# A change to a kernel

A Trainium2 kernel in raw Bass. Each change is traced through the code before it is run; then its result is given, and at the end why.

## The inputs

From the reference program:

~~~python
kernel_name = 'mk_seq_postln_d1_jaxref_r4_3f31a7'
_drawn_inputs = setup_inputs
def setup_inputs(seed: int=0):
    np.random.seed(seed)
    _w = jnp.asarray
    def _L0_attn_setup():
        import math
        import jax, jax.numpy as jnp
        import numpy as np
        NUM_HEADS = 32
        HIDDEN = 1024
        HEAD_DIM = HIDDEN // NUM_HEADS
        NEG_INF = -1e+30
        def _alibi_slopes(n: int) -> jnp.ndarray:
            cp2 = 2 ** math.floor(math.log2(n))
            base = 2.0 ** (-2.0 ** (-(math.log2(cp2) - 3)))
            slopes = base ** np.arange(1, cp2 + 1, dtype=np.float64)
            if cp2 != n:
                extra_base = 2.0 ** (-2.0 ** (-(math.log2(2 * cp2) - 3)))
                rem = min(cp2, n - cp2)
                extra = extra_base ** np.arange(1, 1 + 2 * rem, 2, dtype=np.float64)
                slopes = np.concatenate([slopes, extra])
            return jnp.asarray(slopes, dtype=jnp.float32)
        key = jax.random.key(seed)
        k1, k2, k3 = jax.random.split(key, 3)
        B, S = (2, 512)
        hidden_states = jax.random.normal(k1, (B, S, HIDDEN), dtype=jnp.float32)
        Wqkv = jax.random.normal(k2, (HIDDEN, NUM_HEADS * HEAD_DIM + 2 * HEAD_DIM), dtype=jnp.float32) * 0.02
        Wo = jax.random.normal(k3, (HIDDEN, HIDDEN), dtype=jnp.float32) * 0.02
        return {'hidden_states': hidden_states, 'Wqkv': Wqkv, 'Wo': Wo}
    _L0_attn_in = _L0_attn_setup()
    def _L0_ffn_setup():
        import jax, jax.numpy as jnp
        import numpy as np
        GROUP_SIZE = 128
        QMAX = 7.0
        QMIN = -8.0
        def quantize_dequantize(w):
            out_f, in_f = w.shape
            wg = w.reshape(out_f, in_f // GROUP_SIZE, GROUP_SIZE)
            absmax = jnp.max(jnp.abs(wg), axis=-1, keepdims=True)
            scale = absmax / QMAX
            safe_scale = jnp.where(scale > 0, scale, 1.0)
            q = jnp.clip(jnp.round(wg / safe_scale), QMIN, QMAX)
            wq = q * scale
            return wq.reshape(out_f, in_f)
        key = jax.random.key(seed)
        k1, k2, k3 = jax.random.split(key, 3)
        B, S, D_IN, D_OUT = (4, 512, 1024, 1024)
        x = jax.random.normal(k1, (B, S, D_IN), dtype=jnp.float32)
        weight = jax.random.normal(k2, (D_OUT, D_IN), dtype=jnp.float32) * 0.02
        bias = jax.random.normal(k3, (D_OUT,), dtype=jnp.float32) * 0.02
        return {'x': x, 'weight': weight, 'bias': bias}
    _L0_ffn_in = _L0_ffn_setup()
    _d = {'L0_attn_hidden_states': _L0_attn_in['hidden_states'], 'L0_attn_Wqkv': _L0_attn_in['Wqkv'], 'L0_attn_Wo': _L0_attn_in['Wo'], 'L0_ffn_weight': _L0_ffn_in['weight'], 'L0_ffn_bias': _L0_ffn_in['bias']}
    _x0 = _d['L0_attn_hidden_states']
    _d['L0_attn_hidden_states'] = jax.random.normal(jax.random.fold_in(jax.random.key(seed), 1), (4, 1024, 1024), dtype=_x0.dtype)
    del _x0
    return _d
def setup_inputs(seed=0):
    import zlib
    import numpy as np
    out = dict(_drawn_inputs(seed))
    spreads = {}
    factors = {'L0_ffn_bias': 3.407}
    for name, (base, spread) in spreads.items():
        noise = np.random.default_rng([zlib.crc32(name.encode()), seed]).standard_normal(out[name].shape)
        drawn = base * np.exp(spread * noise) if base else spread * noise
        out[name] = jnp.asarray(drawn.astype(out[name].dtype))
    for name, factor in factors.items():
        out[name] = (out[name] * factor).astype(out[name].dtype)
    return out
~~~

## The kernel

This version passes the check below. Parts that the changes do not touch are left out, as marked.

~~~python
import concourse.bass as bass
from concourse import mybir
from contextlib import ExitStack
import numpy as np
P = 128
B, S, H = 4, 1024, 1024
NH, D = 32, 32
T = B * S
KT = H // P
HPG = P // D
NG = NH // HPG
CH = 512
NCH = T // CH
QKV = NH * D + 2 * D
# ... lines 15 to 17 left out
MASKED = -1e30
SPANS = 16
# ... lines 20 to 34 left out
    distance = np.where(rel <= 0, rel, MASKED).astype(np.float32)
# ... lines 36 to 39 left out
    slope = np.broadcast_to(sl[None, :], (P, NH)).astype(np.float32)
    return {"c_qscale": qscale, "c_distance": distance, "c_qrows": q_rows, "c_krows": k_rows,
            "c_ident": np.eye(P, dtype=np.float32), "c_slope": np.ascontiguousarray(slope)}
class Tally:
    def __init__(self, eng, name, first):
        self.eng, self.reg = eng, eng.alloc_register(name)
        eng.reg_mov(self.reg, first)
    def wait(self, sem, value, to_next):
        if isinstance(value, int):
            self.eng.wait_ge(sem, value)
        else:
            self.eng.wait_ge(sem, self.reg)
            self.eng.reg_add(self.reg, self.reg, to_next)
def raw(ap):
    return ap.bitcast(fp32)
def run_loop(eng, total, unroll, body):
    trips = (total - 1) // unroll
    with eng.Fori(0, trips) as i:
        for u in range(unroll):
            body(i * unroll + u, u, i)
    for t in range(trips * unroll, total):
        body(t, t % unroll, t // unroll)
def edge_loop(eng, total, body):
    for t in range(2):
        body(t, t, 0)
    with eng.Fori(1, total // 2 - 1) as i:
        for u in range(2):
            body(i * 2 + u, u, i)
    for t in range(total - 2, total):
        body(t, t % 2, t // 2)
# ... lines 70 to 72 left out
class Ring:
    def __init__(self, K, banks):
        self.K = K
        self.bank = [n % banks for n in range(K)]
        self.prev = []
        for n in range(K):
            before = [m for m in range(n) if self.bank[m] == self.bank[n]]
            last = [m - K for m in range(K) if self.bank[m] == self.bank[n]]
            self.prev.append(before[-1] if before else last[-1])
    def free(self, t, n):
        return t * self.K + (self.K + self.prev[n] + 1)
def layer(nc, x, wqkv, wo, wf, bias, qscale, distance, qrows, krows, ident_h, slope_h, out):
    def dram(name, shape, dt):
        return nc.dram_tensor(name, shape, dt, kind="Internal").ap()
    q_hi_d = dram("q_hi_d", [NG, P, T], fp32)
    q_lo_d = dram("q_lo_d", [NG, P, T], fp32)
    k_d = dram("k_d", [3 * D, T], fp32)
    v_d = dram("v_d", [P, T // P, D], fp32)
    att_d = dram("att_d", [NG, P, T], fp32)
    sums_d = dram("sums_d", [B * NG, HPG, S], fp32)
    recip_d = dram("recip_d", [B * NG, HPG, S], fp32)
    wo_d = dram("wo_d", [2, P, KT, H], fp32)
    wf_d = dram("wf_d", [2, P, KT, H], fp32)
    project(nc, x, wqkv, wo, wf, qscale, ident_h, q_hi_d, q_lo_d, k_d, v_d, wo_d, wf_d)
# ... lines 97 to 112 stand in the diff
    ctx = ExitStack()
    with ctx:
        def sb(name, shape, dt=fp32):
            return ctx.enter_context(nc.sbuf_tensor(name, shape, dt))
        def sem(name):
            return ctx.enter_context(nc.semaphore(name))
        wq_hi, wq_lo = sb("wq_hi", [P, KT, QKV], f32r), sb("wq_lo", [P, KT, QKV], f32r)
        x_in = sb("x_in", [P, SUB, H])
        xt_hi, xt_lo = sb("xt_hi", [P, 2, KT, CH], f32r), sb("xt_lo", [P, 2, KT, CH], f32r)
# ... lines 122 to 127 left out
        wo_hi, wo_lo = sb("wo_hi", [P, H], f32r), sb("wo_lo", [P, H], f32r)
        ident = sb("ident1", [P, P])
        qscale = sb("qscale", [P, NG])
        seven, credit = sb("seven", [P, KT]), sb("credit", [P, 6])
        top, low, absmax, scale, isz, safe, scale0, rest, inv, half_lo = (sb(f"quant{n}", [P, KT]) for n in range(10))
# ... lines 133 to 139 stand in the diff
        x_loaded = sem("x_loaded")
        tr_done, tr_hi, tr_free = sem("tr_done"), sem("tr_hi"), sem("tr_free")
        mm_done, mm_hi, mm_free = sem("mm_done"), sem("mm_hi"), sem("mm_free")
        q_stored = [sem(f"q_stored{n}") for n in range(2)]
        kv_stored, vt_ready = sem("kv_stored"), sem("vt_ready")
        w_loaded, wo_loaded = sem("w_loaded"), sem("wo_loaded")
        quant_steps = sem("quant_steps")
# ... lines 147 to 212 left out
        def _(pe):
            def product(t, u, c):
                pe.wait_ge(mm_free, mm_ring.free(t, c))
                cols = slice(NH * D, QKV) if c == 0 else slice((c - 1) * P, c * P)
                o = mm_ps[mm_ring.bank[c]][0:cols.stop - cols.start, :]
                for k in range(KT):
                    for n, (w, xt) in enumerate(((wq_hi, xt_hi), (wq_hi, xt_lo), (wq_lo, xt_hi))):
# ... lines 220 to 244 stand in the diff
                        for s in range(SUB):
                            done = nc.tensor.transpose(bank[:, s * D:(s + 1) * D], vt[:, s * P:(s + 1) * P], ident[0:D, 0:D])
                        done.then_inc(tr_done, 1)
                    if c == 3 and not last:
                        pe.wait_ge(x_loaded, t * 16 + 32)
# ... lines 250 to 253 left out
                    if c == 7:
                        pe.wait_ge(quant_steps, t * QSTEPS + QSTEPS)
                        for h in range(2):
                            pe.wait_ge(tr_free, tr_freed(t, TR_W + h) - 1 - h if last else KT + tr_ring.free(t, TR_W + h))
                            bank = tr_ps[tr_ring.bank[TR_W + h]]
                            for j in range(4):
# ... lines 260 to 266 stand in the diff
            for k in range(KT):
                act.wait_ge(tr_done, k + 1)
                nc.scalar.copy(xt_hi[:, 0, k, :], tr_ps[k % 4][:, :]).then_inc(tr_hi, 1)
            for k in range(KT):
                act.wait_ge(wq_in[k % 4], 16 * (k // 4 + 1))
                nc.scalar.copy(wq_hi[:, k, :], stage[:, k % 4, :]).then_inc(wq_hi_done, 1)
            def body(t, u, i):
# ... lines 274 to 300 left out
        def _(dve):
# ... lines 302 to 367 left out
            def fake_quantized(t):
                step, steps = quantizer(t, SCALE_STEPS + 2 * QUOT_STEPS)
                bc = scale[:, :, None].to_broadcast([P, KT, P])
                step(nc.vector.tensor_scalar(q, q, ROUND, ROUND, ALU.add, ALU.subtract))
                step(nc.vector.tensor_scalar(q, q, QMAX, QMIN, ALU.min, ALU.max))
                step(nc.vector.tensor_tensor(q, q, bc, ALU.mult))
                step(nc.vector.tensor_tensor(q, q, w, ALU.subtract))
# ... lines 375 to 381 stand in the diff
                                        ALU.subtract).then_inc(wo_lo_done, 1)
                for c in range(MM):
                    dve.wait_ge(mm_hi, t * MM + c + 1)
                    bank = mm_ps[mm_ring.bank[c]]
                    if c == 0:
                        dve.wait_ge(kv_stored, t * 64 + CREDIT)
                        nc.vector.tensor_tensor(k_lo[:, :], bank[0:D, :], raw(k_hi[:, :]), ALU.subtract).then_inc(mm_free, 1)
                    else:
                        dve.wait_ge(q_stored[(c - 1) % 2], t * (32 * QC // 2) + 32 * ((c - 1) // 2) + CREDIT)
# ... lines 391 to 397 stand in the diff
                    if 3 <= c <= 6 and not last:
                        for k in (2 * (c - 3), 2 * (c - 3) + 1):
# ... lines 400 to 410 stand in the diff
                        for h in range(2):
                            dve.wait_ge(tr_hi, t * (KT + 2) + (KT + h + 1 + (0 if last else KT)))
# ... lines 413 to 421 stand in the diff
    BPH = CH // P
    KR = 3 * D + 4 + SPANS
    SLOTS = 3
    SCB, MXB = 3, 3
    pieces = [(0, h, qb, 0, (qb + 1) * P) for h in range(HPG) for qb in range(BPH)]
# ... lines 427 to 478 left out
    add_list = [(t, x) for t in range(ITS) for x in pool_steps(t) if x[0] == "add"]
# ... lines 480 to 488 left out
    order, at = [], 0
    for step in plan:
        order.append([])
        for kind in step:
            if kind == "M":
                order[-1].append((1, ("piece", at)))
# ... lines 495 to 501 stand in the diff
    mx_use = {x: n for n, x in enumerate(mx_list)}
    assert len(mx_use) == len(mx_list) == ITS * (len(pieces) + HALF)
    sc_ring = Ring(SC, SCB)
    PR = 6
    PUTS = 16 * 2
    LOADS = 16 * (3 * HALF + 2)
    DIAG = [n for n, (c, i) in enumerate(units) if i >= BPH * c]
    assert sorted(cuts) == DIAG
    ctx = ExitStack()
    with ctx:
        def sb(name, shape, dt=fp32):
            return ctx.enter_context(nc.sbuf_tensor(name, shape, dt))
        def sem(name):
            return ctx.enter_context(nc.semaphore(name))
        q3 = [None, sb("q3_1", [P, HALF, HPG, CH], f32r)[:, :, :, :], None]
        for n, at in ((0, 0), (2, KT // 2)):
            q3[n] = w3[2][:, at:at + KT // 2, :].rearrange("p (c a) (x q) -> p c (a x) q", c=HALF, q=CH)
        k3 = [sb(f"k3_{n}", [P, S], f32r) for n in range(SLOTS)]
        v = [sb(f"v_{n}", [P, QB, D]) for n in range(SLOTS)]
        probs = sb("probs", [P, PR, HPG, CH])
        distance = sb("distance", [P, S])
        ident = sb("ident2", [P, P])
        slope = sb("slope", [P, NH])
        ones = sb("ones", [P, D])
        credit = sb("credit2", [P, 6])
        unused = sb("unused", [P, MXB, CH], bf16)
        mx = sb("mx", [P, 3 * BPH * HPG])
        mx1 = sb("mx1", [P, BPH * HPG])
# ... lines 530 to 539 stand in the diff
        mx_done, mx_free = sem("mx_done"), sem("mx_free")
        mx1_done = sem("mx1_done")
# ... lines 542 to 560 stand in the diff
            for row, half in ((3 * D + 2, mxt_hi), (3 * D + 3, mxt_lo)):
                sp.dma_start(raw(q3[u][row:row + 1, c, :, :]).rearrange("r h q -> r (h q)"), raw(half[:, c, :])).then_inc(neg_max[u][c], 16)
        def put_att(sp, t, c):
            b, g = t // NG, t % NG
            sp.wait_ge(att_done, t * HALF + (c + 1) + CREDIT)
            sp.wait_ge(sums_done, t * HALF + (c + 1))
            sp.dma_start(att_d[bass.ds(g, 1), :, bass.ds(b * S + c * CH, CH)].rearrange("g p q -> p (g q)"), att[:, c, :]).then_inc(att_stored[c], 16)
# ... lines 568 to 583 stand in the diff
            put_max(sp, 0, 0, 1)
            def body(t, u, i):
                first, last, before_last = (isinstance(t, int) and t == n for n in (0, ITS - 1, ITS - 2))
                if not first:
                    put_max(sp, t, u, 1)
                    sp.wait_ge(pv_done, block_done["V", NU - 1, t - 1])
                if not last and not before_last:
                    load(sp, t + 2, (u + 2) % SLOTS)
                if first:
                    for w, src, arrived in zip(w3[:2], (wo_d[0], wo_d[1]), w3_in):
                        sp.dma_start(raw(w[:, :, :]), src).then_inc(arrived, 16)
                if last:
                    sp.dma_start(raw(w3[2][:, :, :]), wf_d[0]).then_inc(w3_in[2], 16)
                if not first:
                    put_att(sp, t - 1, 1)
                if last:
                    for c in range(HALF):
# ... lines 601 to 624 stand in the diff
                nc.gpsimd.affine_select(out=block_of, in_=block_of, compare_op=ALU.is_ge, fill=0.0, base=0,
                                        pattern=[[0, HPG], [1, P]], channel_multiplier=-1).then_inc(cut_done, 1)
            def add(t, source, to, h0, h1):
                pool.wait_ge(pv_done, block_done["V", to, t])
                pool.wait_ge(exp_done, t * EXPS + (EXPS + HPG * (source + 1)))
# ... lines 630 to 637 left out
            def body(t, u, i):
                for step in pool_steps(t):
                    if step[0] == "cut":
                        cut(t, step[1])
                    else:
                        add(t, *step[1:])
            every_step(ITS, SLOTS, body)
        @block.tensor
        def _(pe):
# ... lines 647 to 688 left out
            def total(t, n):
# ... lines 690 to 702 left out
                for h in range(HPG):
                    last = nc.tensor.matmul(sum_ps[h * D:(h + 1) * D, lo - c * CH:lo - c * CH + N], ones[:, :], probs[:, n % PR, h, 0:N],
                                            start=(n == mine[0]), stop=(n == mine[-1]))
                last.then_inc(pv_done, 1)
            def block_product(kind, n, t):
                if kind == "V":
# ... lines 709 to 717 stand in the diff
            def body(t, u, i):
                first, last = t == 0, t == ITS - 1
                nu = (u + 1) % SLOTS
                if not last:
                    pe.wait_ge(loaded[nu], (i + (2 if nu == 0 else 1)) * LOADS)
                for n in range(NU):
# ... lines 724 to 726 left out
                    for kind in plan[n]:
# ... lines 728 to 730 left out
                        elif kind[0] in "VO":
                            product = (kind[0], int(kind[1:].rstrip("-")), t - kind.count("-"))
                            if product in products and not late_in_last(product):
                                block_product(*product)
                        elif maxima and maxima[0][1][0] == ("piece" if kind == "M" else "turn"):
                            w, item = maxima.pop(0)
                            maxima_item(w, w % SLOTS, item)
                    assert not maxima
            every_step(ITS, SLOTS, body)
            for product in tail:
# ... lines 741 to 747 stand in the diff
                nc.scalar.copy(k3[n][3 * D:KR, :].rearrange("r (a q) -> r a q", a=2),
                               probs[3 * D:KR, 2, 0:2, :]).then_inc(rows_set, 1)
            act.wait_ge(rows_set, 2 * SLOTS)
# ... lines 751 to 754 left out
            def body(t, u, i):
                g = t % NG
                for n in range(NU):
                    _, N = span(units[n])
                    heads = heads_at_once(units[n])
                    old = t * NU + n - PR
                    if old >= 0:
                        ot, on = old // NU, old % NU
                        act.wait_ge(pv_done, max(block_done.get((kind, on, ot), 0) for kind in "VO"))
                        if (ot, on) in read_by_add:
                            act.wait_ge(add_done, read_by_add[ot, on])
                    for h in range(HPG):
                        use = scores_of[n] + h // heads
                        if h % heads == 0:
                            act.wait_ge(sc_done, t * SC + (use + 1))
                        at = (h % heads) * N
                        nc.scalar.activation(probs[:, n % PR, h, 0:N], sc_ps[sc_ring.bank[use]][:, at:at + N], ACT.Exp,
                                             scale=slope[:, bass.ds(g * HPG + h, 1)]).then_inc(exp_done, 1)
                    if n in sums_at and t >= sums_at[n][0]:
                        take_sums(t - sums_at[n][0], sums_at[n][1])
            every_step(ITS, SLOTS, body)
# ... lines 776 to 782 stand in the diff
                dve.wait_ge(mx_done, use + 1)
                bank = mx_ps[use % MXB]
                if kind == "piece":
                    _, h, qb, k0, keys = pieces[m]
                    d0 = S - P - qb * P + k0
# ... lines 788 to 809 left out
            def body(t, u, i):
                last = t == ITS - 1
                for n in range(NU):
                    for w, item in maxima_of(t, n):
                        reduce_item(w, item)
                    if n in evacuate_at and t >= evacuate_at[n][0]:
                        evacuate(t - evacuate_at[n][0], evacuate_at[n][1])
                    if last and n == BPH:
                        dve.wait_ge(sums_back, 16)
# ... lines 819 to 827 stand in the diff
    HV = H // CH
    LSTEPS = 8
    ctx = ExitStack()
    with ctx:
        def sb(name, shape, dt=fp32):
            return ctx.enter_context(nc.sbuf_tensor(name, shape, dt))
        def sem(name):
# ... lines 835 to 842 stand in the diff
        yb = sb("yb", [P, H])
        yt_hi, yt_lo = sb("yt_hi", [P, KT, P], f32r), sb("yt_lo", [P, KT, P], f32r)
        z = sb("z", [P, 2, H])
        bias, credit = sb("bias", [P, H]), sb("credit3", [P, 2])
        ident = sb("ident3", [P, P])
        stats = [sb(f"stats{n}", [P, HV, 6]) for n in range(2)]
        mv = [sb(f"mv{n}", [P, 2]) for n in range(2)]
# ... lines 850 to 857 stand in the diff
        yb_done, yt_turned, yt_hi_done, yt_lo_done = sem("yb_done"), sem("yt_turned"), sem("yt_hi_done"), sem("yt_lo_done")
        f_done, z_sum, stored = sem("f_done"), sem("z_sum"), [sem(f"stored{n}") for n in range(2)]
# ... lines 860 to 881 stand in the diff
                sp.wait_ge(ln_steps[1], t * LSTEPS + LSTEPS)
                sp.dma_start(out_v[:, bass.ds(t, 1), :], z[:, u:u + 1, :]).then_inc(stored[u], 16)
            edge_loop(sp, NT, body)
            store(NT - 2, 0)
# ... lines 886 to 889 left out
        def _(pe):
            def product(ps, done, lhs, rhs, h):
                for k in range(KT):
                    for n, (a, w) in enumerate(((lhs[0], rhs[0]), (lhs[0], rhs[1]), (lhs[1], rhs[0]))):
                        last = nc.tensor.matmul(ps[h][:, :], a[:, k, :], w[:, k, h * CH:(h + 1) * CH],
                                                start=(k == 0 and n == 0), stop=(k == KT - 1 and n == 2))
                last.then_inc(done, 1)
# ... lines 897 to 904 left out
            def turn(t, u):
                pe.wait_ge(ln_steps[0], t * LSTEPS + LSTEPS)
                pe.wait_ge(yt_lo_done, t * 2)
                for j in range(2):
                    for k in range(4):
# ... lines 910 to 916 stand in the diff
                first = isinstance(t, int) and t == 0
                pe.wait_ge(at_lo_done, t + 1)
# ... lines 919 to 924 stand in the diff
                if not first:
                    linear(t - 1, 1 - u)
            edge_loop(pe, NT, body)
            turn(NT - 1, (NT - 1) % 2)
            linear(NT - 1, (NT - 1) % 2)
        @block.scalar
        def _(act):
            def split_hi(t, u, first=False):
# ... lines 933 to 939 stand in the diff
            def turned_hi(t, first=False):
                if not first:
                    act.wait_ge(f_done, t * HV)
                for j in range(2):
                    act.wait_ge(yt_turned, t * 2 + (j + 1))
                    nc.scalar.copy(yt_hi[:, j * 4:j * 4 + 4, :], t_ps[j][:, :].rearrange("p (k q) -> p k q", q=P)).then_inc(yt_hi_done, 1)
            split_hi(0, 0, True)
            def body(t, u, i):
                first, second = (isinstance(t, int) and t == n for n in (0, 1))
                last = isinstance(t, int) and t == NT - 1
                if not first and not second:
                    root(t - 2, 1)
                if not first:
                    turned_hi(t - 1)
                if not last:
                    split_hi(t + 1, 1 - u, first)
                root(t, 0)
            edge_loop(act, NT, body)
            root(NT - 2, 1)
            turned_hi(NT - 1)
            root(NT - 1, 1)
        @block.gpsimd
# ... lines 962 to 968 stand in the diff
                nc.gpsimd.tensor_tensor(yb[:, :], y[:, u, :], bias[:, :], ALU.add).then_inc(yb_done, 1)
            def body(t, u, i):
                add_bias(t, u)
# ... lines 972 to 983 stand in the diff
                cols = slice(h * CH, (h + 1) * CH)
                dve.wait_ge(done, t * HV + (h + 1))
                nc.vector.tensor_tensor(to[:, u, cols], ps[h][:, :], other[:, cols], ALU.add).then_inc(sums, 1)
                dve.wait_ge(sums, t * HV + (h + 1))
# ... lines 988 to 1009 left out
            def turned_lo(t):
                if not (isinstance(t, int) and t == 0):
                    dve.wait_ge(f_done, t * HV)
                for j in range(2):
                    dve.wait_ge(yt_hi_done, t * 2 + (j + 1))
                    nc.vector.tensor_tensor(yt_lo[:, j * 4:j * 4 + 4, :], t_ps[j][:, :].rearrange("p (k q) -> p k q", q=P),
                                            raw(yt_hi[:, j * 4:j * 4 + 4, :]), ALU.subtract).then_inc(yt_lo_done, 1)
            def z_half(t, u, i, h):
                if h == 0:
                    dve.wait_ge(yb_done, t + 1)
# ... lines 1020 to 1027 stand in the diff
                if not first and not second:
                    z_half(t - 2, u, i - 1, 1)
                    norm(t - 2, u, 1)
                    dve.wait_ge(yt_turned, (t - 1) * 2)
# ... lines 1032 to 1044 stand in the diff
            edge_loop(dve, NT, body)
            z_half(NT - 2, 0, NT // 2 - 1, 1)
            norm(NT - 2, 0, 1)
            turned_lo(NT - 1)
# ... lines 1049 to 1069 left out
~~~

## The check

Each version is built for the chip and then run in the instruction-level simulator with its race detector on. The run must end, and the outputs must be finite and agree with the reference within bounds. A version can fail by a data race, a semaphore race, a deadlock, NaN or inf, wrong values, a read of memory that it has not written, or a refusal by the build. The simulator fills memory that was never written with NaN and refuses most reads of bytes that still belong to an earlier tile.

## Change 1, to the kernel above

~~~diff
--- before.py
+++ after.py
@@ -97,16 +97,21 @@
     with ExitStack() as ctx:
         w3 = [ctx.enter_context(nc.sbuf_tensor(n, [P, KT, H], f32r)) for n in ("fo_hi", "fo_lo", "ff_hi")]
         w3_in = [ctx.enter_context(nc.semaphore(n)) for n in ("fo_hi_in", "fo_lo_in", "ff_hi_in")]
+        at_first = ctx.enter_context(nc.sbuf_tensor("at_first", [P, KT, P], fp32))
+        recip_first = ctx.enter_context(nc.sbuf_tensor("recip_first", [P, KT, P], fp32))
+        late = ctx.enter_context(nc.sbuf_tensor("late", [P, P], fp32))
+        at_loaded = [ctx.enter_context(nc.semaphore(f"at_loaded{n}")) for n in range(2)]
+        late_in, recip_stored = (ctx.enter_context(nc.semaphore(n)) for n in ("late_in", "recip_stored"))
         attend(nc, distance, qrows, krows, ident_h, slope_h, q_hi_d, q_lo_d, k_d, v_d, att_d, sums_d, recip_d,
-               wo_d, wf_d, w3, w3_in)
-        finish(nc, x, bias, ident_h, att_d, recip_d, wf_d, w3, w3_in, out)
+               wo_d, wf_d, w3, w3_in, at_first, recip_first, at_loaded, late, late_in, recip_stored)
+        finish(nc, x, bias, ident_h, att_d, recip_d, wf_d, w3, w3_in, at_first, recip_first, at_loaded, late, late_in, recip_stored, out)
 def project(nc, x, wqkv, wo, wf, qscale_h, ident_h, q_hi_d, q_lo_d, k_d, v_d, wo_d, wf_d):
     x_v = x.rearrange("b s h -> (b s) h").rearrange("(c s p) h -> p c s h", p=P, s=CH // P)
     SUB = CH // P
     QC = NG
     MM = QC + 1
     TR = KT + 2 + 1
-    mm_ring, tr_ring = Ring(MM, 4), Ring(TR, 4)
+    mm_ring, tr_ring = Ring(MM, 3), Ring(TR, 4)
     TR_V, TR_X, TR_W = 0, 1, 1 + KT
     SCALE_STEPS, QUOT_STEPS = 12, 12
     QSTEPS = SCALE_STEPS + 2 * QUOT_STEPS + 5
@@ -133,7 +138,7 @@
         half_hi = sb("half_hi", [P, KT], f32r)
         quot_hi, quot_lo, part = sb("quot_hi", [P, KT // 2, P], f32r), sb("quot_lo", [P, KT // 2, P]), sb("part", [P, KT // 2, P])
         psum = [ctx.enter_context(nc.psum_tensor(f"ps{n}", [P, CH], fp32)) for n in range(8)]
-        mm_ps, tr_ps = psum[:4], psum[4:]
+        mm_ps, tr_ps = psum[:3], psum[4:]
         consts_in = sem("consts_in")
         wq_in = [sem(f"wq_in{n}") for n in range(4)]
         wq_hi_done, wq_lo_done = sem("wq_hi_done"), sem("wq_lo_done")
@@ -220,25 +225,39 @@
                         last = nc.tensor.matmul(o, w[:, k, cols], xt[:, u, k, :], start=(k == 0 and n == 0),
                                                 stop=(k == KT - 1 and n == 2))
                 last.then_inc(mm_done, 1)
+            def first_products():
+                for k in range(KT):
+                    pe.wait_ge(wq_lo_done, k + 1)
+                    for c in range(3):
+                        if k == 0:
+                            pe.wait_ge(mm_free, mm_ring.free(0, c))
+                        cols = slice(NH * D, QKV) if c == 0 else slice((c - 1) * P, c * P)
+                        o = mm_ps[mm_ring.bank[c]][0:cols.stop - cols.start, :]
+                        for n, (w, xt) in enumerate(((wq_hi, xt_hi), (wq_hi, xt_lo), (wq_lo, xt_hi))):
+                            last = nc.tensor.matmul(o, w[:, k, cols], xt[:, 0, k, :], start=(k == 0 and n == 0),
+                                                    stop=(k == KT - 1 and n == 2))
+                        if k == KT - 1:
+                            last.then_inc(mm_done, 1)
             def transpose_x(bank, k):
                 for s in range(SUB):
                     last = nc.tensor.transpose(bank[:, s * P:(s + 1) * P], x_in[:, s, k * P:(k + 1) * P], ident[:, :])
                 last.then_inc(tr_done, 1)
-            v_chunks = Tally(pe, "v_chunks", 1)
+            v_chunks = Tally(pe, "v_chunks", 3)
             pe.wait_ge(consts_in, 32)
             pe.wait_ge(x_loaded, 16)
             for k in range(KT):
                 if k >= 4:
                     pe.wait_ge(tr_free, TR + k - 3)
                 transpose_x(tr_ps[k % 4], k)
-            pe.wait_ge(wq_lo_done, KT)
             pe.wait_ge(tr_free, TR + KT)
-            def body(t, u, i):
-                last = isinstance(t, int) and t == NCH - 1
+            first_products()
+            def body(t, u, i):
+                first, last = isinstance(t, int) and t == 0, isinstance(t, int) and t == NCH - 1
                 pe.wait_ge(tr_free, t * TR + (KT + TR_X + KT))
                 for c in range(MM):
-                    product(t, u, c)
-                    if c == 1:
+                    if not (first and c < 3):
+                        product(t, u, c)
+                    if c == (3 if first else 1):
                         pe.wait_ge(tr_free, KT + tr_ring.free(t, TR_V))
                         v_chunks.wait(vt_ready, t + 1, 1)
                         bank = tr_ps[tr_ring.bank[TR_V]]
@@ -260,7 +279,7 @@
                                 i = h * 4 + j
                                 done = nc.tensor.transpose(bank[:, j * P:(j + 1) * P], stage[:, 2, i * P:(i + 1) * P], ident[:, :])
                             done.then_inc(tr_done, 1)
-            run_loop(pe, NCH, 2, body)
+            edge_loop(pe, NCH, body)
         @block.scalar
         def _(act):
             act.wait_ge(consts_in, 32)
@@ -375,7 +394,7 @@
                 step(nc.vector.tensor_tensor(r, w, q, ALU.add))
                 assert steps[0] == QSTEPS
             def body(t, u, i):
-                last = isinstance(t, int) and t == NCH - 1
+                first, last = isinstance(t, int) and t == 0, isinstance(t, int) and t == NCH - 1
                 dve.wait_ge(wo_hi_done, t + 1)
                 dve.wait_ge(wo_stored, t * 32 + CREDIT)
                 nc.vector.tensor_tensor(wo_lo[:, :], stage[:, WO_STAGE, 0:H], raw(wo_hi[:, :]),
@@ -391,7 +410,7 @@
                         nc.vector.scalar_tensor_tensor(out=q_lo[:, (c - 1) % 2, :], in0=bank[:, :], scalar=qscale[:, c - 1:c],
                                                        in1=raw(q_hi[:, (c - 1) % 2, :]),
                                                        op0=ALU.mult, op1=ALU.subtract).then_inc(mm_free, 1)
-                    if c == 1:
+                    if c == (3 if first else 1):
                         dve.wait_ge(tr_done, tr_uses(t, TR_V))
                         nc.vector.tensor_copy(v_sb[:, :, :], tr_ps[tr_ring.bank[TR_V]][:, 0:SUB * D]
                                               .rearrange("p (s d) -> p s d", d=D)).then_inc(tr_free, 1)
@@ -400,11 +419,12 @@
                             dve.wait_ge(tr_hi, t * (KT + 2) + (KT + k + 1))
                             nc.vector.tensor_tensor(xt_lo[:, 1 - u, k, :], tr_ps[tr_ring.bank[TR_X + k]][:, :],
                                                     raw(xt_hi[:, 1 - u, k, :]), ALU.subtract).then_inc(tr_free, 1)
-                    if c == 0:
+                    n = c - 2 if first else c
+                    if n == 0:
                         group_scales(t)
-                    if c <= 3:
-                        quotients(t, c // 2, c % 2 == 0)
-                    elif c == 4:
+                    if 0 <= n <= 3:
+                        quotients(t, n // 2, n % 2 == 0)
+                    elif n == 4:
                         fake_quantized(t)
                     if c == 7:
                         dve.wait_ge(wf_stored, t * 32 + CREDIT)
@@ -413,9 +433,9 @@
                             nc.vector.tensor_tensor(wf_lo[:, h * 4:h * 4 + 4, :],
                                                     tr_ps[tr_ring.bank[TR_W + h]][:, :].rearrange("p (j o) -> p j o", o=P),
                                                     raw(wf_hi[:, h * 4:h * 4 + 4, :]), ALU.subtract).then_inc(tr_free, 1)
-            run_loop(dve, NCH, 2, body)
+            edge_loop(dve, NCH, body)
 def attend(nc, distance_h, qrows_h, krows_h, ident_h, slope_h, q_hi_d, q_lo_d, k_d, v_d, att_d, sums_d, recip_d,
-           wo_d, wf_d, w3, w3_in):
+           wo_d, wf_d, w3, w3_in, at_first, recip_first, at_loaded, late, late_in, recip_stored):
     ITS = B * NG
     QB = S // P
     HALF = S // CH
@@ -495,7 +515,9 @@
                 at += 1
             elif kind in ("T", "L"):
                 order[-1].append((1, ("turn", 0)) if kind == "T" else (0, ("turn", 1)))
-    first_maxima = [(0, x) for step in order for ahead, x in step if ahead] + [(0, ("turn", 1))]
+    half = BPH * HPG
+    first_maxima = [(0, ("piece", n)) for n in range(half)] + [(0, ("turn", 0))]
+    first_maxima += [(0, ("piece", n)) for n in range(half, len(pieces))] + [(0, ("turn", 1))]
     def maxima_of(t, n):
         return [(t + ahead, x) for ahead, x in order[n] if t + ahead < ITS and (t + ahead > 0)]
     mx_list = first_maxima + [x for t in range(ITS) for n in range(NU) for x in maxima_of(t, n)]
@@ -530,10 +552,11 @@
         mxt_hi, mxt_lo = sb("mxt_hi", [BPH * HPG, HALF, P], f32r), sb("mxt_lo", [BPH * HPG, HALF, P], f32r)
         att, sums = sb("att", [P, HALF, CH]), sb("sums", [P, HALF, CH])
         EARLY = ITS - 4
-        early, late = sb("early", [EARLY * HPG, S]), sb("late", [P, P])
+        early = sb("early", [EARLY * HPG, S])
         psum = [ctx.enter_context(nc.psum_tensor(f"pa{n}", [P, CH], fp32)) for n in range(8)]
         sc_ps, mx_ps, out_ps, sum_ps = psum[:SCB], psum[SCB:SCB + MXB], psum[6], psum[7]
-        consts_in, rows_set, ones_set = sem("consts_in2"), sem("rows_set"), sem("ones_set")
+        first_in, distance_in, consts_in = sem("first_in"), sem("distance_in"), sem("consts_in2")
+        rows_set, ones_set = sem("rows_set"), sem("ones_set")
         loaded = [sem(f"loaded{n}") for n in range(SLOTS)]
         neg_max = [[sem(f"neg_max{n}{c}") for c in range(HALF)] for n in range(SLOTS)]
         sc_done = sem("sc_done")
@@ -542,19 +565,23 @@
         mxt_hi_done = sem("mxt_hi_done")
         exp_done, cut_done = sem("exp_done"), sem("cut_done")
         pv_done, att_done, sums_done, add_done = sem("pv_done"), sem("att_done"), sem("sums_done"), sem("add_done")
-        sums_back, recip_done, recip_stored = sem("sums_back"), sem("recip_done"), sem("recip_stored")
+        sums_back, recip_done = sem("sums_back"), sem("recip_done")
         att_stored = [sem(f"att_stored{c}") for c in range(HALF)]
         block = ctx.enter_context(nc.Block())
         def piece_cols(p):
             return p if p < 16 else 16 + (p - 16) // 2 + 16 * ((p - 16) % 2)
+        def load_queries(sp, t, u, c, arrived):
+            b, g = t // NG, t % NG
+            for row, half in ((0, q_hi_d), (D, q_hi_d), (2 * D, q_lo_d)):
+                src = half[g, :, b * S + c * CH:b * S + (c + 1) * CH].rearrange("(h d) q -> d h q", d=D)
+                sp.dma_start(raw(q3[u][row:row + D, c, :, :]), src).then_inc(arrived, 16)
+        def load_keys(sp, t, u, arrived):
+            sp.dma_start(raw(k3[u][0:3 * D, :]), k_d[:, bass.ds(t // NG * S, S)]).then_inc(arrived, 16)
         def load(sp, t, u):
-            b, g = t // NG, t % NG
-            tok = bass.ds(b * S, S)
-            for row, half in ((0, q_hi_d), (D, q_hi_d), (2 * D, q_lo_d)):
-                for c in range(HALF):
-                    src = half[g, :, b * S + c * CH:b * S + (c + 1) * CH].rearrange("(h d) q -> d h q", d=D)
-                    sp.dma_start(raw(q3[u][row:row + D, c, :, :]), src).then_inc(loaded[u], 16)
-            sp.dma_start(raw(k3[u][0:3 * D, :]), k_d[:, tok]).then_inc(loaded[u], 16)
+            b = t // NG
+            for c in range(HALF):
+                load_queries(sp, t, u, c, loaded[u])
+            load_keys(sp, t, u, loaded[u])
             sp.dma_start(v[u][:, :, :], v_d[:, bass.ds(b * QB, QB), :]).then_inc(loaded[u], 16)
         def put_max(sp, t, u, c):
             sp.wait_ge(mx_free, mx_use[t, ("turn", c)] + 1)
@@ -568,16 +595,14 @@
             sp.dma_start(sums_d[bass.ds(t, 1), :, c * CH:(c + 1) * CH].rearrange("t h q -> (t h) q"),
                          sums[0:P:D, c, :]).then_inc(att_stored[c], 16)
         early_d = [d[0:EARLY].rearrange("t h q -> (t h) q") for d in (sums_d, recip_d)]
-        late_d = [d[EARLY:ITS].rearrange("t h (a q) -> (t h a) q", q=P) for d in (sums_d, recip_d)]
+        late_d = sums_d[EARLY:ITS].rearrange("t h (a q) -> (t h a) q", q=P)
         @block.sync
         def _(sp):
-            load(sp, 0, 0)
-            sp.dma_start(distance[:, :], distance_h).then_inc(consts_in, 16)
-            sp.dma_start(ident[:, :], ident_h).then_inc(consts_in, 16)
-            for c in range(HALF):
-                sp.dma_start(probs[3 * D:KR, c, :, :], qrows_h[:, None, c * CH:(c + 1) * CH].to_broadcast([KR - 3 * D, HPG, CH])).then_inc(consts_in, 16)
-            sp.dma_start(probs[3 * D:KR, 2, 0:2, :], krows_h.rearrange("r (a q) -> r a q", a=2)).then_inc(consts_in, 16)
-            sp.dma_start(slope[:, :], slope_h).then_inc(consts_in, 16)
+            load_keys(sp, 0, 0, first_in)
+            load_queries(sp, 0, 0, 0, first_in)
+            sp.dma_start(distance[:, :], distance_h).then_inc(distance_in, 16)
+            load_queries(sp, 0, 0, 1, loaded[0])
+            sp.dma_start(v[0][:, :, :], v_d[:, bass.ds(0, QB), :]).then_inc(loaded[0], 16)
             load(sp, 1, 1)
             sp.wait_ge(rows_set, 2 * SLOTS)
             put_max(sp, 0, 0, 0)
@@ -601,24 +626,25 @@
                         sp.wait_ge(att_stored[c], EARLY * 32 + CREDIT)
                     sp.dma_start(early[:, :], early_d[0]).then_inc(sums_back, 16)
                 put_att(sp, t, 0)
+                if last:
+                    sp.wait_ge(recip_done, 1)
+                    sp.dma_start(early_d[1], early[:, :]).then_inc(recip_stored, 16)
+                    sp.wait_ge(recip_stored, 16)
+                    load_attended(sp, att_d, recip_d, at_first, recip_first, at_loaded[0], 0)
                 if not last:
                     put_max(sp, t + 1, (u + 1) % SLOTS, 0)
             every_step(ITS, SLOTS, body)
             put_att(sp, ITS - 1, 1)
             for c in range(HALF):
                 sp.wait_ge(att_stored[c], 32 * ITS + CREDIT)
-            sp.dma_start(late[:, :], late_d[0]).then_inc(sums_back, 16)
-            sp.wait_ge(recip_done, 1)
-            sp.dma_start(early_d[1], early[:, :]).then_inc(recip_stored, 16)
-            sp.wait_ge(recip_done, 2)
-            sp.dma_start(late_d[1], late[:, :]).then_inc(recip_stored, 16)
-            sp.wait_ge(recip_stored, 32)
+            sp.dma_start(late[:, :], late_d).then_inc(late_in, 16)
         @block.gpsimd
         def _(pool):
             for n, (count, first) in enumerate(((exp_done, EXPS), (att_done, CREDIT),
                                                 (att_stored[0], CREDIT), (att_stored[1], CREDIT))):
                 pool.memset(credit[:, n:n + 1], 0.0).then_inc(count, first)
             pool.memset(ones[:, :], 1.0).then_inc(ones_set, 1)
+            pool.memset(credit[:, 5:6], 0.0).then_inc(loaded[0], 16 * (3 + 1))
             def cut(t, n):
                 pool.wait_ge(exp_done, t * EXPS + (EXPS + HPG * (n + 1)))
                 block_of = probs[:, n % PR, :, 0:P]
@@ -709,9 +735,12 @@
                     values(t, t % SLOTS, n)
                 else:
                     total(t, n)
-            pe.wait_ge(consts_in, 16 * 6)
-            pe.wait_ge(loaded[0], LOADS)
+            pe.wait_ge(first_in, 16 * (3 + 1))
             for w, item in first_maxima:
+                if item == ("turn", 0):
+                    pe.wait_ge(consts_in, 16 * 5)
+                if item == ("piece", half):
+                    pe.wait_ge(loaded[0], LOADS)
                 maxima_item(0, 0, item)
             pe.wait_ge(rows_set, 2 * SLOTS)
             pe.wait_ge(ones_set, 1)
@@ -741,7 +770,12 @@
                 block_product(*product)
         @block.scalar
         def _(act):
-            act.wait_ge(consts_in, 16 * 6)
+            act.dma_start(ident[:, :], ident_h).then_inc(consts_in, 16)
+            for c in range(HALF):
+                act.dma_start(probs[3 * D:KR, c, :, :], qrows_h[:, None, c * CH:(c + 1) * CH].to_broadcast([KR - 3 * D, HPG, CH])).then_inc(consts_in, 16)
+            act.dma_start(probs[3 * D:KR, 2, 0:2, :], krows_h.rearrange("r (a q) -> r a q", a=2)).then_inc(consts_in, 16)
+            act.dma_start(slope[:, :], slope_h).then_inc(consts_in, 16)
+            act.wait_ge(consts_in, 16 * 5)
             for n in range(SLOTS):
                 nc.scalar.copy(q3[n][3 * D:KR, :, :, :].rearrange("r c h q -> r (c h q)"),
                                probs[3 * D:KR, 0:2, :, :].rearrange("r a b q -> r (a b q)")).then_inc(rows_set, 1)
@@ -776,7 +810,7 @@
             take_sums(ITS - 1, 1)
         @block.vector
         def _(dve):
-            dve.wait_ge(consts_in, 16 * 6)
+            dve.wait_ge(distance_in, 16)
             def reduce_item(w, item):
                 kind, m = item
                 use = mx_use[w, item]
@@ -819,9 +853,13 @@
                         nc.vector.reciprocal(early[:, :], early[:, :]).then_inc(recip_done, 1)
             every_step(ITS, SLOTS, body)
             evacuate(ITS - 1, 1)
-            dve.wait_ge(sums_back, 32)
-            nc.vector.reciprocal(late[:, :], late[:, :]).then_inc(recip_done, 1)
-def finish(nc, x, bias_h, ident_h, att_d, recip_d, wf_d, w3, w3_in, out):
+def load_attended(sp, att_d, recip_d, at_in, recip, loaded, t):
+    sp.dma_start(at_in[:, :, :], att_d[:, :, bass.ds(t * P, P)].rearrange("g p q -> p g q")).then_inc(loaded, 16)
+    b, at = t // (S // P), (t % (S // P)) * P
+    for h in range(HPG):
+        src = recip_d[bass.ds(b * NG, NG), h, bass.ds(at, P)]
+        sp.dma_start(recip[h * D:(h + 1) * D, :, :], src[None, :, :].to_broadcast([D, NG, P])).then_inc(loaded, 16)
+def finish(nc, x, bias_h, ident_h, att_d, recip_d, wf_d, w3, w3_in, at_first, recip_first, at_loaded, late, late_in, recip_stored, out):
     NT = T // P
     x_v = x.rearrange("b s h -> (b s) h").rearrange("(t p) h -> p t h", p=P)
     out_v = out.rearrange("b s h -> (b s) h").rearrange("(t p) h -> p t h", p=P)
@@ -835,8 +873,8 @@
             return ctx.enter_context(nc.semaphore(name))
         wo_hi, wo_lo, wf_hi = w3
         wf_lo = sb("ff_lo", [P, KT, H], f32r)
-        at_in = sb("at_in", [P, KT, P])
-        recip = sb("recip", [P, KT, P])
+        at_in = [at_first, sb("at_in", [P, KT, P])]
+        recip = [recip_first, sb("recip", [P, KT, P])]
         at_hi, at_lo = sb("at_hi", [P, 2, KT, P], f32r), sb("at_lo", [P, 2, KT, P], f32r)
         x_in = sb("x3_in", [P, 2, H])
         y = sb("y", [P, 2, H])
@@ -850,8 +888,8 @@
         var_eps, std, rstd0, ratio, fix, rstd = ([sb(f"ln{k}{n}", [P, 1]) for n in range(2)] for k in range(6))
         psum = [ctx.enter_context(nc.psum_tensor(f"pf{n}", [P, CH], fp32)) for n in range(6)]
         o_ps, f_ps, t_ps = psum[0:2], psum[2:4], psum[4:6]
-        consts_in, wf_lo_in, at_norm = sem("consts_in3"), sem("wf_lo_in"), sem("at_norm")
-        at_loaded, x_loaded = sem("at_loaded"), [sem(f"x3_loaded{n}") for n in range(2)]
+        ident_in, bias_in, wf_lo_in, at_norm = sem("ident_in3"), sem("bias_in"), sem("wf_lo_in"), sem("at_norm")
+        late_done, x_loaded = sem("late_done"), [sem(f"x3_loaded{n}") for n in range(2)]
         at_hi_done, at_lo_done = sem("at_hi_done"), sem("at_lo_done")
         o_done, y_sum, ln_steps = sem("o_done"), sem("y_sum"), [sem(f"ln_steps{n}") for n in range(2)]
         std_done = [sem(f"std_done{n}") for n in range(2)]
@@ -860,22 +898,29 @@
         block = ctx.enter_context(nc.Block())
         @block.sync
         def _(sp):
-            sp.dma_start(bias[:, :], bias_h[None, :].to_broadcast([P, H])).then_inc(consts_in, 16)
-            sp.dma_start(ident[:, :], ident_h).then_inc(consts_in, 16)
-            def load(t, u):
-                sp.dma_start(at_in[:, :, :], att_d[:, :, bass.ds(t * P, P)].rearrange("g p q -> p g q")).then_inc(at_loaded, 16)
-                b, at = t // (S // P), (t % (S // P)) * P
-                for h in range(HPG):
-                    src = recip_d[bass.ds(b * NG, NG), h, bass.ds(at, P)]
-                    sp.dma_start(recip[h * D:(h + 1) * D, :, :], src[None, :, :].to_broadcast([D, NG, P])).then_inc(at_loaded, 16)
+            def load_at(t, u):
+                load_attended(sp, att_d, recip_d, at_in[u], recip[u], at_loaded[u], t)
+            def load_x(t, u):
                 sp.dma_start(x_in[:, u:u + 1, :], x_v[:, bass.ds(t, 1), :]).then_inc(x_loaded[u], 16)
-            load(0, 0)
+            load_x(0, 0)
+            load_at(1, 1)
+            sp.dma_start(ident[:, :], ident_h).then_inc(ident_in, 16)
             sp.dma_start(raw(wf_lo[:, :, :]), wf_d[1]).then_inc(wf_lo_in, 16)
+            sp.dma_start(bias[:, :], bias_h[None, :].to_broadcast([P, H])).then_inc(bias_in, 16)
+            sp.wait_ge(late_done, 1)
+            sp.dma_start(recip_d[B * NG - 4:B * NG].rearrange("t h (a q) -> (t h a) q", q=P), late[:, :]).then_inc(recip_stored, 16)
             def body(t, u, i):
                 first, last = isinstance(t, int) and t == 0, isinstance(t, int) and t == NT - 1
+                before_last = isinstance(t, int) and t == NT - 2
                 if not last:
                     sp.wait_ge(at_lo_done, t + 1)
-                    load(t + 1, 1 - u)
+                    if not first:
+                        sp.wait_ge(y_sum, t * HV)
+                    load_x(t + 1, 1 - u)
+                if not last and not before_last:
+                    load_at(t + 2, u)
+                if first:
+                    sp.wait_ge(recip_stored, 32)
                 if not first and not (isinstance(t, int) and t == 1):
                     store(t - 2, u)
             def store(t, u):
@@ -910,7 +955,6 @@
                         cols = slice((j * 4 + k) * P, (j * 4 + k + 1) * P)
                         last = nc.tensor.transpose(t_ps[j][:, k * P:(k + 1) * P], y[:, u, cols], ident[:, :])
                     last.then_inc(yt_turned, 1)
-            pe.wait_ge(consts_in, 32)
             pe.wait_ge(w3_in[0], 16)
             pe.wait_ge(w3_in[1], 16)
             def body(t, u, i):
@@ -919,6 +963,8 @@
                 pe.wait_ge(y_sum, t * HV)
                 at = (at_hi[:, u, :, :], at_lo[:, u, :, :])
                 product(o_ps, o_done, at, (wo_hi, wo_lo), 0)
+                if isinstance(t, int) and t == 1:
+                    pe.wait_ge(ident_in, 16)
                 if not first:
                     turn(t - 1, 1 - u)
                 product(o_ps, o_done, at, (wo_hi, wo_lo), 1)
@@ -933,7 +979,7 @@
                 act.wait_ge(at_norm, t + 1)
                 if not first:
                     act.wait_ge(o_done, (t - 1) * HV)
-                nc.scalar.copy(at_hi[:, u, :, :], at_in[:, :, :]).then_inc(at_hi_done, 1)
+                nc.scalar.copy(at_hi[:, u, :, :], at_in[u][:, :, :]).then_inc(at_hi_done, 1)
             def root(t, which):
                 act.wait_ge(ln_steps[which], t * LSTEPS + 3)
                 nc.scalar.activation(std[which][:, :], var_eps[which][:, :], ACT.Sqrt).then_inc(std_done[which], 1)
@@ -962,7 +1008,7 @@
         def _(pool):
             for u in range(2):
                 pool.memset(credit[:, u:u + 1], 0.0).then_inc(stored[u], CREDIT)
-            pool.wait_ge(consts_in, 32)
+            pool.wait_ge(bias_in, 16)
             def add_bias(t, u):
                 pool.wait_ge(ln_steps[0], t * LSTEPS + LSTEPS)
                 pool.wait_ge(z_sum, t * HV)
@@ -972,12 +1018,12 @@
             edge_loop(pool, NT, body)
         @block.vector
         def _(dve):
-            def normalize(t):
-                dve.wait_ge(at_loaded, (t + 1) * 16 * (1 + HPG))
-                nc.vector.tensor_tensor(at_in[:, :, :], at_in[:, :, :], recip[:, :, :], ALU.mult).then_inc(at_norm, 1)
+            def normalize(t, u, i):
+                dve.wait_ge(at_loaded[u], i * (16 * (1 + HPG)) + 16 * (1 + HPG))
+                nc.vector.tensor_tensor(at_in[u][:, :, :], at_in[u][:, :, :], recip[u][:, :, :], ALU.mult).then_inc(at_norm, 1)
             def split_lo(t, u):
                 dve.wait_ge(at_hi_done, t + 1)
-                nc.vector.tensor_tensor(at_lo[:, u, :, :], at_in[:, :, :], raw(at_hi[:, u, :, :]),
+                nc.vector.tensor_tensor(at_lo[:, u, :, :], at_in[u][:, :, :], raw(at_hi[:, u, :, :]),
                                         ALU.subtract).then_inc(at_lo_done, 1)
             def sum_and_stats(t, u, which, h):
                 done, ps, other, to, sums = ((o_done, o_ps, x_in[:, u, :], y, y_sum), (f_done, f_ps, yb, z, z_sum))[which]
@@ -1020,8 +1066,12 @@
                     dve.wait_ge(stored[u], i * 16 + CREDIT)
                 sum_and_stats(t, u, 1, h)
             stats_done = [Tally(dve, f"stats_done{n}", first * LSTEPS + 1) for n, first in enumerate((2, 0))]
-            normalize(0)
+            normalize(0, 0, 0)
             split_lo(0, 0)
+            normalize(1, 1, 0)
+            split_lo(1, 1)
+            dve.wait_ge(late_in, 16)
+            nc.vector.reciprocal(late[:, :], late[:, :]).then_inc(late_done, 1)
             def body(t, u, i):
                 first, second = (isinstance(t, int) and t == n for n in (0, 1))
                 last = isinstance(t, int) and t == NT - 1
@@ -1032,13 +1082,13 @@
                     dve.wait_ge(yb_done, t - 1)
                 dve.wait_ge(x_loaded[u], i * 16 + 16)
                 sum_and_stats(t, u, 0, 0)
-                if not last:
-                    normalize(t + 1)
+                if not first and not last:
+                    normalize(t + 1, 1 - u, i + u)
                 if not first:
                     turned_lo(t - 1)
                 sum_and_stats(t, u, 0, 1)
                 norm(t, u, 0)
-                if not last:
+                if not first and not last:
                     split_lo(t + 1, 1 - u)
                 if not first:
                     z_half(t - 1, 1 - u, i if u == 1 else i - 1, 0)
~~~

### Trace

1. Hunks, in order.
   - Top level: `at_first`, `recip_first`, `late` and five semaphores move outside `attend`/`finish`.
   - `project`: `mm_ring` drops to 3 banks and `mm_ps = psum[:3]`. `first_products` runs chunk 0's c=0..2 k-outer. `v_chunks` starts at 3, PE and DVE use `edge_loop`, and in chunk 0 the V turn moves to c=3 and the quantizer shifts by 2.
   - `attend`: `first_maxima` is reordered. `consts_in` splits into `distance_in` and `consts_in` (on the ACT queue), and tile 0's load into `first_in` and a partial `loaded[0]`. Tile 0 is loaded early, and `late` is only loaded there.
   - `finish`: `at_in`/`recip` get two buffers, `at_loaded` is per slot, the `late` reciprocal moves in, the constant semaphores are split, and `load_x` is separated from `load_at`.

2. `mm_ring` with K=9 and 3 banks. `prev[0..2]` = -3, -2, -1, so `free(0,0..2)` = 7, 8, 9. c=3 needs 10, c=4 needs 11, and c=8 has prev 5 and needs 15. Under 4 banks `free(0,0)` was 9, so the passing code already held a credit of at least 9. At t=1, c=0 needs 9+7=16, which is chunk 0's seventh release (c=6, the bank's last user). Banks and counts agree. ACT's reads are in left-out lines.

3. `first_products` keeps three groups open at once. They sit in banks 0, 1 and 2, and the Trainium skill's PSUM page says a first matmul clears bits only in its own bank and quadrants, so no group loses bits. Are the operands ready? `pe.wait_ge(tr_free, TR + KT)` stands before the call and follows every xt_lo subtract of the prelude. `wq_lo_done >= k+1` covers slice k, and its hi half is an input of that subtract. `mm_done` rises in order c=0, 1, 2 at k=7, as ACT expects.

4. Chunk 0 on PE: c=0..2 skip the product. At c=3 the product waits `mm_free` 10, which is DVE's `k_lo` at c=0. DVE gets there with `mm_hi` 1, which of PE's products needs only `mm_done` 1.
   - The V turn then waits `tr_free` 8+9=17 (19 already reached) and `vt_ready` 1 from c=0's evacuation. DVE reads V at its own c=3, after `mm_hi` 4, which PE reached before the V turn.
   - Ring order stays V, X0, X1, ...: both engines place the V branch before the X branch at c=3. X3 on bank 0 waits V's release, which DVE issues before its X work. No cycle.

5. Quantizer shift: n=c-2 gives `group_scales` at c=2, quotients at c=2..5 and `fake_quantized` at c=6. PE needs `quant_steps` 41 at c=7, and DVE's c=7 block comes after its c=6. The step order is unchanged.

6. `edge_loop` with NCH=8: t=0,1 are ints, Fori i=1,2 gives t=2..5, then 6,7. `Tally` uses ints for t=0,1 and the register starts at t=2 needing 3, so `v_chunks` = 3 is right. Any DVE tally in the omitted lines cannot be judged.

7. SBUF in `attend`, bytes per partition: w3 98304; q3_1 16384; k3 12288; v 3072; probs 49152; distance 4096; ident 512; slope 128; ones 128; credit 24; unused 3072; mx 192; mx1 64; mxt 2048; att and sums 8192; early 4096; late 512; new 8192. The sum is 210456. The Trainium skill's SBUF page gives 224-16 KiB, about 208 KiB, leaving about 2,400 bytes, enough for small padding. `finish`: 131072 + 16384 + 512 + 16384 + 16384 + 4096 + 8192 + 8192 + 4096 + 512 = 205824 plus well under 1 KiB of statistics. It fits.

8. `first_in`: keys 16 + three query DMAs 48 = 64, equal to `16 * (3 + 1)`. `loaded[0]`: three c=1 query DMAs plus v give 64, the Pool memset adds 64, total 128 = LOADS. Could load(3) fill a gap? It is issued at t=1 after `pv_done` of t=0, and PE reached that only past its wait for 128. The memset precedes any Pool wait, so no deadlock.

9. The first 16 pieces have chunk index 0 and half=16, so they need q c=0 and keys only. Turn 0 needs `ident`: PE waits `consts_in` 80, and ACT's DMAs are 16+32+16+16 = 80. DVE's printed constant use is `distance`, covered by `distance_in`. Pieces 16 on wait `loaded[0]`. Is turn 0 placed before those pieces a hazard? SP's `put_max` uses `mx_use`, which follows the new list, and the length assert still balances: pieces plus two turns. The inside of `maxima_item` is left out. PE's remaining setup still waits `rows_set`.

10. Last iteration on SP: `early` is loaded after `att_stored` reaches `EARLY*32+CREDIT`, DVE inverts it at n==BPH, SP then waits `recip_done` 1, stores, waits `recip_stored` 16 and loads tile 0. Tile 0 needs b=0, rows 0..7 of `recip_d` and `att_d`, within the 28 early ones. Could later puts fill that count? `att` and `sums` each have one slot per c, so puts of one c follow the evacuation that reuses it; that evacuation's wait is left out. Nothing on another engine waits on SP's final put before `recip_done`, so the stall closes.

11. End of `attend`: SP waits all `att_stored`, then loads `late` into an outer buffer under the outer `late_in`. Tile 0's load also targets outer buffers, so reused inner SBUF is untouched by DMAs in flight.

12. `finish` start: DVE does tiles 0 and 1, ACT's `split_hi(1,1,first)` at t=0 waits `at_norm` 2, and DVE's `split_lo(1,1)` waits `at_hi_done` 2. Then `late_in`, reciprocal, `late_done`. SP issued `load_at(1,1)` before waiting `late_done`, so no cycle. The `late` store goes to rows 28..31; tiles 1 and 2 read rows 0..7, and `recip_stored` 32 is waited at t=0, before any load of tiles 24+.

13. Reuse: `load_at(t+2,u)` waits `at_lo_done >= t+1`, which follows normalize, ACT's hi copy and the lo subtract on slot u. `normalize(t+1,1-u,i+u)`: t=1 gives index 1 on slot 0, wait 160, tile 2's load. t=2 (i=1) gives slot 1, index 1, tile 3. t=30 (i=15) gives tile 31, index 15.
   - `load_x(t+1,1-u)` waits `y_sum >= 2t`, so tile t-1's halves have been read. At t=1 that is 2, slot 0.
   - ACT's `at_hi[1-u]` still waits `o_done (t)*HV`.

14. Split constants: `ident` is first used by `turn(0)` at t=1, where t is an int and PE waits `ident_in`. `bias` is read only by Pool, behind `bias_in`. The wf waits are outside the hunks.

15. Weighing: counts, banks, slots and space close on the printed lines. The riskiest new access is the early read of `att_d`/`recip_d` into `at_first`/`recip_first`, closed by the `att_stored` wait and `sp.wait_ge(recip_stored, 16)`. Remaining doubt lies in left-out lines (ACT's bank choice, `maxima_item`, DVE tallies) and the SBUF margin of about 2,400 bytes. The forecast is a pass.

Verdict before the run: it passes the check (chance of passing: 82 in 100).

### Result

The version passed the check.

## Why change 1 passed

A near version failed with a data race:

~~~text
RaceCondition: Single-core race (core 0)
WRITE(x3_in) without proper synchronization with prior op READ(x3_in) which is DVE instruction #3839, but this WRITE is only synchronized with DVE instructions through #3838. The current op is SDMA packets on HWDGE queue of SP (qSPDynamicHW) engines 0,1,2,3,4,5,6,7,8,9,10,11,12,13,14,15 (#766 on engine 0).
Prior Instruction I-23179 : DVE TensorTensor wait:S[o_done]>=1 out=[dt.float32@y_set:[[2048, 128], [1, 512]]] in=[dt.float32@pf0_set:[[512, 128], [1, 512]], dt.float32@x3_in_set:[[2048, 128], [1, 512]]] op=AluOpType.add  update:S[y_sum]++1
[cut]
~~~

From that version to this one:

~~~diff
--- before.py
+++ after.py
@@ -915,4 +915,6 @@
                 if not last:
                     sp.wait_ge(at_lo_done, t + 1)
+                    if not first:
+                        sp.wait_ge(y_sum, t * HV)
                     load_x(t + 1, 1 - u)
                 if not last and not before_last:
~~~

The version holds because `load_x(t + 1, 1 - u)` now has its own guard, `sp.wait_ge(y_sum, t * HV)`. That load overwrites the `x_in` slot of tile t-1.

The older kernel relied on `sp.wait_ge(at_lo_done, t + 1)`. There `split_lo(t)` was issued in body t-1 after both `sum_and_stats` calls, so its increment also covered the reads of `x_in`. Change 1 moves `split_lo(1, 1)` ahead of the loop. At t=1 the wait asks for `at_lo_done` 2, which the prelude supplies before tile 0's sums. `load_x(2, 0)` could then overwrite slot 0 early. From t=2 on, `split_lo(t)` again follows tile t-1's sums, so the exposed trip is t=1.

The near version lacks only the added lines. Its message names an SP DMA write to `x3_in` against DVE #3839, an add that waits `o_done` >= 1 and increments `y_sum`: tile 0's first half. SP was ordered only through #3838, likely the `late` reciprocal behind `late_done`. With the line, t=1 waits `y_sum` 2, both halves.

The deciding rule comes from the code and the message: a semaphore does not cover what its engine did after the increment.

On a chip. No chip run of this version is shown, and a pass in the simulator leaves that open.

The trace in hindsight. The forecast was right. Step 13 decided it: it quotes `y_sum >= 2t`, and at t=1 "that is 2, slot 0", which closes the near version's race. It did not note that `at_lo_done` had stopped covering those reads, and step 15 ranked the early read of `att_d`/`recip_d` as riskier.

Step 1 miscounts: the diff creates four semaphores at the top level, not five (two in `at_loaded`, `late_in` and `recip_stored`). Nothing rests on that count. The ring values 7 to 16, the 210456 and 205824 bytes, and the counts 64, 80, 128 and 160 recount correctly.

Steps 2, 4, 6, 9 and 10 rest partly on left-out lines: the credits, ACT's bank choice, `vt_ready`, DVE tallies, `maxima_item` and the evacuation wait. The pass settles these for the checker, and the SBUF margin too.

To carry over. When a producer step is hoisted into a prelude, check each wait on its semaphore for reads that it covered only by program order, here tile 0's `x_in` sums behind `at_lo_done`, and recount the first trips.
